# A change to a kernel

A Trainium2 kernel in Tile for eight cores. Each change is traced through the code before it is run; then its result is given, and at the end why.

## The inputs

From the reference program:

~~~python
kernel_name = 'mk_cond_resid_d4_seqx_r4_97d714'
~~~

The reference program's inputs, by name, type and shape, before any split over the cores:

~~~text
x: bfloat16 [2, 1024, 256]
cond_8: bfloat16 [2, 8]
L0_cond_skill_gate: bfloat16 [8, 256, 1024]
L0_cond_skill_up: bfloat16 [8, 256, 1024]
L0_cond_skill_down: bfloat16 [8, 1024, 256]
L0_cond_shared_gate: bfloat16 [256, 1024]
L0_cond_shared_up: bfloat16 [256, 1024]
L0_cond_shared_down: bfloat16 [1024, 256]
L1_cond_W_base: bfloat16 [256, 256]
L1_cond_b_base: bfloat16 [256]
L1_cond_As: bfloat16 [8, 16, 256]
L1_cond_Bs: bfloat16 [8, 256, 16]
L2_cond_weight: bfloat16 [8, 256, 256]
L2_cond_mask: bfloat16 [256, 256]
L2_cond_bias: bfloat16 [256]
L3_cond_weight: bfloat16 [8, 256, 256]
L3_cond_mask: bfloat16 [256, 256]
L3_cond_bias: bfloat16 [256]
~~~

## The kernel

This version passes the check below.

~~~python
import concourse.bass as bass
import concourse.tile as tile
from concourse import mybir
from concourse.libnrt import PhysicalAddress, get_dma_mask_from_physical, logical_to_physical_core_id
BF = mybir.dt.bfloat16
F32 = mybir.dt.float32
U32 = mybir.dt.uint32
ALU = mybir.AluOpType
ACT = mybir.ActivationFunctionType
ALL = ("core_a", "core_b", "hbm")
SUB = ("core_b", "hbm")
ENG = mybir.EngineType
def input_shard_spec():
    return {
        "x": ("core_a", SUB, None),
        "cond_8": ("core_a", None),
        "L2_cond_weight": (None, SUB, None),
        "L2_cond_mask": (SUB, None),
        "L3_cond_weight": (None, SUB, None),
        "L3_cond_mask": (SUB, None),
        "L3_cond_bias": (SUB,),
    }
class Route:
    def __init__(self, arm):
        self.arm = arm
        self.me = arm.logical % 8
        self.base = arm.logical - self.me
    def phys(self, rank):
        return logical_to_physical_core_id(self.base + rank, self.arm.node_id_4)
    def to(self, rank):
        dst = self.phys(rank)
        pa = PhysicalAddress.from_phys(dst, node_id=self.arm.node_id_4)
        mask = get_dma_mask_from_physical(self.arm.pa.phys, dst)
        return dict(pid=pa.pnc, routing_id=pa.rid, dma_engine_mask=mask)
    def arrivals(self, ranks):
        me = self.arm.pa.phys
        return sum(get_dma_mask_from_physical(self.phys(r), me).bit_count() for r in ranks)
def kernel(tc, ins, outs):
    nc = tc.nc
    out = outs[0]
    x, cond = ins["x"], ins["cond_8"]
    def dram(h, offset, ap):
        base = h[tuple(slice(None) for _ in h.shape)]
        return bass.AP(tensor=base.tensor, offset=base.offset + offset, ap=ap)
    from contextlib import ExitStack
    with ExitStack() as st:
        st.enter_context(tc.manual_schedule())
        cst = st.enter_context(tc.sbuf_pool(name="cst", bufs=1))
        wp = st.enter_context(tc.sbuf_pool(name="wp", bufs=1))
        hp = st.enter_context(tc.sbuf_pool(name="hp", bufs=3))
        pg = st.enter_context(tc.psum_pool(name="pg", bufs=2))
        pm = st.enter_context(tc.psum_pool(name="pm", bufs=1))
        pa = st.enter_context(tc.psum_pool(name="pa", bufs=1))
        a2 = cst.tile([128, 2, 256], BF, name="a2")
        mall = cst.tile([128, 4, 3, 64], BF, name="mall")
        pieces = ((0, 128), (128, 64), (192, 64))
        yall = [cst.tile([n, 8, 256], BF, name=f"yall{i}") for i, (_, n) in enumerate(pieces)]
        coll = tc.collective(
            replica_groups=[list(range(8))], shared_outs=[a2[:], mall[:]] + [y[:] for y in yall], sems=5
        )
        cc = st.enter_context(coll)
        s_a2, s_m, *s_y = cc.sems
        ident = cst.tile([128, 128], BF, name="ident")
        nc.gpsimd.memset(ident[:], 1.0)
        nc.gpsimd.affine_select(
            out=ident[:], in_=ident[:], compare_op=ALU.is_equal, fill=0.0, base=0,
            pattern=[[-1, 128]], channel_multiplier=1,
        )
        zero = cst.tile([128, 512], BF, name="zero")
        nc.vector.memset(zero[:], 0.0)
        warm = pm.tile([128, 512], F32, name="warm", tag="misc")
        def heat(n, cols=512):
            for _ in range(n):
                nc.tensor.matmul(warm[:, 0:cols], lhsT=zero[:, 0:128], rhs=zero[:, 0:cols], start=True, stop=True)
        heat(4)
        heat(1, 128)
        gate = [wp.tile([128, 2, 1024], BF, name=f"gate{m}") for m in range(3)]
        up = [wp.tile([128, 2, 1024], BF, name=f"up{m}") for m in range(3)]
        down = [wp.tile([128, 8, 256], BF, name=f"down{m}") for m in range(3)]
        def load_w(eng, t, s, lo, n):
            eng.dma_start(
                out=t[:, :, lo : lo + n], in_=s.rearrange("(p k) i -> p k i", k=2)[:, :, lo : lo + n]
            )
        def load_d(m, src, it, n):
            nc.sync.dma_start(
                out=down[m][:, it : it + n, :],
                in_=src.rearrange("(t p) h -> p t h", p=128)[:, it : it + n, :],
            )
        sg, su, sd = (ins["L0_cond_shared_" + n][:, :] for n in ("gate", "up", "down"))
        xs = cst.tile([128, 2, 256], BF, name="xs")
        nc.sync.dma_start(out=xs[:], in_=x[0, :, :].rearrange("(p j) h -> p j h", j=2))
        load_w(nc.scalar, gate[0], sg, 0, 256)
        load_w(nc.sync, up[0], su, 0, 256)
        load_w(nc.sync, gate[0], sg, 256, 256)
        load_w(nc.sync, up[0], su, 256, 256)
        load_w(nc.sync, gate[0], sg, 512, 512)
        load_w(nc.sync, up[0], su, 512, 512)
        load_d(0, sd, 0, 4)
        load_d(0, sd, 4, 4)
        gz = cst.tile([128, 1], BF, name="gz")
        nc.scalar.activation(out=gz[:], in_=zero[:, 0:1], func=ACT.Gelu_apprx_tanh)
        lg = cst.tile([128, 8], BF, name="lg")
        nc.gpsimd.dma_start(out=lg[:], in_=dram(cond, 0, [[0, 128], [1, 8]]))
        w2 = cst.tile([128, 2, 512], BF, name="w2")
        w3 = cst.tile([128, 2, 512], BF, name="w3")
        m2 = cst.tile([32, 512], BF, name="m2")
        m3 = cst.tile([128, 512], BF, name="m3")
        def load_cond(eng, t, n):
            for gh in range(2):
                eng.dma_start(
                    out=t[:, gh, :],
                    in_=ins[n][4 * gh : 4 * gh + 4, :, :].rearrange("g (o k) t -> (g o) (k t)", k=2),
                )
        load_cond(nc.gpsimd, w2, "L2_cond_weight")
        nc.gpsimd.dma_start(
            out=m2[:], in_=ins["L2_cond_mask"][:, :].rearrange("(o k) t -> o (k t)", k=2)
        )
        load_cond(nc.sync, w3, "L3_cond_weight")
        nc.sync.dma_start(
            out=m3[:], in_=dram(ins["L3_cond_mask"], 0, [[0, 4], [512, 32], [1, 512]])
        )
        ones = cst.tile([1, 128], BF, name="ones")
        nc.vector.memset(ones[:], 1.0)
        mine = cst.tile([128, 3, 64], BF, name="mine")
        nc.vector.memset(mine[:, 2], 0.0)
        eyes = cst.tile([128, 2, 64], BF, name="eyes")
        nc.vector.memset(eyes[:], 0.0)
        pid = nc.vector.partition_id()
        acc = [pa.tile([128, 2, n], F32, name=f"acc{i}") for i, (_, n) in enumerate(pieces)]
        xT = [cst.tile([128, 256], BF, name=f"xT{k}") for k in range(2)]
        for i, (c, n) in enumerate(pieces):
            for k in range(2):
                nc.tensor.matmul(
                    acc[i][:, k, :], lhsT=xs[:, c // 128, k::2], rhs=ident[:, c % 128 : c % 128 + n],
                    start=k == 0, stop=False, skip_group_check=True,
                )
        heat(1, 256)
        for i in (0, 1, 2):
            c, n = pieces[i]
            nc.vector.tensor_copy(out=xT[0][:, c : c + n], in_=acc[i][:, 0])
        for i in (1, 2, 0):
            c, n = pieces[i]
            nc.scalar.copy(out=xT[1][:, c : c + n], in_=acc[i][:, 1])
        for k in range(2):
            nc.vector.tensor_copy(out=eyes[:, k, k::2], in_=ident[:, bass.ds((pid % 4) * 32, 32)])
        X = mybir.AxisListType.X
        g4 = cst.tile([128, 4], F32, name="g4")
        sel = cst.tile([128, 32], F32, name="sel")
        e8 = cst.tile([128, 8], F32, name="e8")
        nc.vector.tensor_reduce(out=g4[:], in_=ident[:].rearrange("p (g o) -> p g o", g=4), axis=X, op=ALU.add)
        nc.vector.tensor_reduce(out=sel[:], in_=ident[:].rearrange("p (g o) -> p o g", g=4), axis=X, op=ALU.add)
        nc.vector.tensor_reduce(out=e8[:], in_=ident[:].rearrange("p (e r) -> p e r", e=8), axis=X, op=ALU.add)
        lgf = cst.tile([128, 8], F32, name="lgf")
        nc.vector.tensor_copy(out=lgf[:], in_=lg[:])
        lp = cst.tile([128, 2, 4], F32, name="lp")
        lps = cst.tile([128, 2], F32, name="lps")
        S = cst.tile([128, 2, 32], BF, name="S")
        nc.vector.tensor_tensor(
            out=lp[:], in0=lgf[:].rearrange("p (h g) -> p h g", h=2),
            in1=g4[:].unsqueeze(1).to_broadcast([128, 2, 4]), op=ALU.mult,
        )
        nc.vector.tensor_reduce(out=lps[:], in_=lp[:], axis=X, op=ALU.add)
        for gh in range(2):
            nc.vector.tensor_scalar(
                out=S[:, gh, :], in0=sel[:], scalar1=lps[:, gh : gh + 1], scalar2=None, op0=ALU.mult
            )
        top = cst.tile([128, 8], F32, name="top")
        nc.vector.max(out=top[:], in_=lgf[:])
        idx = cst.tile([128, 8], U32, name="idx")
        nc.vector.max_index(out=idx[:], in_max=top[:], in_values=lgf[:])
        dl = cst.tile([128, 1], F32, name="dl")
        nc.vector.tensor_sub(out=dl[:], in0=top[:, 0:1], in1=top[:, 1:2])
        wb = cst.tile([128, 2, 256], BF, name="wb")
        as_ = cst.tile([128, 256], BF, name="as_")
        b1 = cst.tile([128, 2], BF, name="b1")
        b2 = cst.tile([128, 2], BF, name="b2")
        b3 = cst.tile([1, 64], BF, name="b3")
        eds = []
        for m in (1, 2):
            e = nc.sync.value_load(idx[0:1, m - 1 : m], min_val=0, max_val=7)
            eg, eu, ed = (
                ins["L0_cond_skill_" + n][bass.ds(e, 1), :, :].rearrange("o a b -> (o a) b")
                for n in ("gate", "up", "down")
            )
            eds.append(ed)
            for lo in (0, 512):
                load_w(nc.sync, gate[m], eg, lo, 512)
                load_w(nc.sync, up[m], eu, lo, 512)
            if m == 1:
                nc.sync.dma_start(out=wb[:], in_=ins["L1_cond_W_base"][:, :].rearrange("(p k) c -> p k c", k=2))
                nc.sync.dma_start(out=as_[:], in_=ins["L1_cond_As"][:, :, :].rearrange("e r c -> (e r) c"))
                nc.sync.dma_start(out=b1[:], in_=ins["L1_cond_b_base"][:].rearrange("(p k) -> p k", k=2))
                nc.sync.dma_start(out=b2[:], in_=ins["L2_cond_bias"][:].rearrange("(p k) -> p k", k=2))
                nc.sync.dma_start(out=b3[:], in_=dram(ins["L3_cond_bias"], 0, [[0, 1], [1, 64]]))
        for m in (1, 2):
            load_d(m, eds[m - 1], 0, 4)
            load_d(m, eds[m - 1], 4, 4)
        ew = cst.tile([128, 2], F32, name="ew")
        hs = {}
        def gu(m, pr):
            g = pg.tile([128, 2, 256], F32, name="g", tag="g")
            u = pg.tile([128, 2, 256], F32, name="u", tag="u")
            for t, w in ((g, gate[m]), (u, up[m])):
                for i in range(2):
                    c = (2 * pr + i) * 128
                    for k in range(2):
                        nc.tensor.matmul(
                            t[:, i, :], lhsT=w[:, k, c : c + 128],
                            rhs=xT[k][:],
                            start=k == 0, stop=k == 1,
                        )
            ge = hp.tile([128, 2, 256], BF, name="ge")
            nc.scalar.activation(out=ge[:], in_=g[:], func=ACT.Gelu_apprx_tanh)
            h = hp.tile([128, 2, 256], BF, name="h", bufs=12)
            if m == 0:
                nc.vector.tensor_mul(out=h[:], in0=ge[:], in1=u[:])
            else:
                nc.vector.scalar_tensor_tensor(
                    out=h[:], in0=ge[:], scalar=ew[:, m - 1 : m], in1=u[:], op0=ALU.mult, op1=ALU.mult
                )
            hs[m, pr] = h
        def dn(m, pr, i):
            h = hs[m, pr]
            c, n = pieces[i]
            for t in range(2):
                for k in range(2):
                    nc.tensor.matmul(
                        acc[i][:, k, :], lhsT=down[m][:, 2 * pr + t, k::2], rhs=h[:, t, c : c + n],
                        start=False, stop=(m, pr, t) == (2, 3, 1), skip_group_check=True,
                    )
        def dns(m, pr):
            for i in range(3):
                dn(m, pr, i)
        gu(0, 0)
        gu(0, 1)
        th = cst.tile([128, 1], F32, name="th")
        nc.scalar.activation(out=th[:], in_=dl[:], func=ACT.Tanh, scale=0.5)
        nc.vector.tensor_scalar(out=ew[:, 0:1], in0=th[:], scalar1=0.5, scalar2=0.5, op0=ALU.mult, op1=ALU.add)
        nc.vector.tensor_scalar(out=ew[:, 1:2], in0=th[:], scalar1=-0.5, scalar2=0.5, op0=ALU.mult, op1=ALU.add)
        p2 = pm.tile([32, 512], F32, name="p2", tag="misc")
        for gh in range(2):
            nc.tensor.matmul(p2[:], lhsT=S[:, gh, :], rhs=w2[:, gh, :], start=gh == 0, stop=gh == 1)
        mine2 = cst.tile([32, 512], BF, name="mine2")
        nc.vector.tensor_mul(out=mine2[:], in0=p2[:], in1=m2[:])
        bs = cst.tile([128, 8, 2, 16], BF, name="bs")
        nc.gpsimd.dma_start(
            out=bs[:].rearrange("p e k r -> p e (k r)"),
            in_=ins["L1_cond_Bs"][:, :, :].rearrange("e (p k) r -> p e (k r)", k=2),
        )
        for arm in tc.SwitchCoreId([ENG.Pool], n=128):
            r = Route(arm)
            lo = 32 * (r.me % 4)
            for peer in range(4):
                cc.remote_dma(
                    a2[lo : lo + 32].rearrange("p k t -> p (k t)"), mine2[:],
                    remote_sem=s_a2, **r.to((r.me & 4) + peer),
                )
            cc.wait_inc(s_a2, r.arrivals([(r.me & 4) + q for q in range(4)]), acquire=[a2[:]])
        gu(0, 2)
        gu(0, 3)
        w3m = cst.tile([128, 2, 512], BF, name="w3m")
        for gh in range(2):
            nc.vector.tensor_mul(out=w3m[:, gh], in0=w3[:, gh], in1=m3[:])
        dns(0, 0)
        dns(0, 1)
        yl8 = cst.tile([128, 8], F32, name="yl8")
        yLf = cst.tile([128, 1], F32, name="yLf")
        nc.vector.scalar_tensor_tensor(out=yl8[:], in0=e8[:], scalar=2.0, in1=lgf[:], op0=ALU.mult, op1=ALU.mult)
        nc.vector.tensor_reduce(out=yLf[:], in_=yl8[:], axis=X, op=ALU.add)
        bsk = cst.tile([128, 2, 128], BF, name="bsk")
        nc.vector.tensor_copy(
            out=bsk[:].rearrange("p k (e r) -> p k e r", e=8), in_=bs[:].rearrange("p e k r -> p k e r")
        )
        p3 = pm.tile([128, 2, 2, 32], F32, name="p3", tag="misc")
        for k in range(2):
            for b in range(2):
                for gh in range(2):
                    nc.tensor.matmul(
                        p3[:, k, b, :], lhsT=w3m[:, gh, b * 256 + k : (b + 1) * 256 : 2], rhs=S[:, gh, :],
                        start=gh == 0, stop=gh == 1, skip_group_check=True,
                    )
        a3 = cst.tile([128, 2, 64], BF, name="a3")
        nc.vector.tensor_tensor(
            out=a3[:].rearrange("p k (o b) -> p k o b", b=2), in0=p3[:].rearrange("p k b o -> p k o b"),
            in1=eyes[:].rearrange("p k (o b) -> p k o b", b=2), op=ALU.add,
        )
        gu(1, 0)
        dns(0, 2)
        gu(1, 1)
        pp = pm.tile([128, 2, 64], F32, name="pp", tag="misc")
        for kk in range(2):
            for k in range(2):
                nc.tensor.matmul(
                    pp[:, kk, :], lhsT=a2[:, k, kk::2], rhs=a3[:, k, :], start=k == 0, stop=k == 1,
                    skip_group_check=True,
                )
        P = cst.tile([128, 2, 64], BF, name="P")
        nc.vector.tensor_tensor(out=P[:], in0=pp[:], in1=a3[:], op=ALU.add)
        dns(0, 3)
        gu(1, 2)
        pl = pm.tile([128, 64], F32, name="pl", tag="misc")
        for k in range(2):
            nc.tensor.matmul(pl[:], lhsT=bsk[:, k, :], rhs=P[:, k, :], start=k == 0, stop=k == 1)
        Ls = cst.tile([128, 64], BF, name="Ls")
        nc.vector.tensor_scalar(out=Ls[:], in0=pl[:], scalar1=yLf[:], scalar2=None, op0=ALU.mult)
        gu(1, 3)
        pM = pm.tile([128, 3, 64], F32, name="pM", tag="misc")
        for kk in range(2):
            for k in range(2):
                nc.tensor.matmul(
                    pM[:, kk, :], lhsT=wb[:, k, kk::2], rhs=P[:, k, :], start=k == 0, stop=False,
                    skip_group_check=True,
                )
            nc.tensor.matmul(pM[:, kk, :], lhsT=as_[:, kk::2], rhs=Ls[:], start=False, stop=True, skip_group_check=True)
        for n, (b, v) in enumerate(((b1, P), (b2, a3))):
            for k in range(2):
                nc.tensor.matmul(
                    pM[0:1, 2, :], lhsT=b[:, k : k + 1], rhs=v[:, k, :], start=n + k == 0, stop=n + k == 2,
                    skip_group_check=True,
                )
        nc.vector.tensor_tensor(out=mine[:, 0:2], in0=pM[:, 0:2], in1=P[:], op=ALU.add)
        nc.vector.tensor_tensor(out=mine[0:1, 2], in0=pM[0:1, 2], in1=b3[:], op=ALU.add)
        for arm in tc.SwitchCoreId([ENG.Pool], n=128):
            r = Route(arm)
            for peer in range(4):
                cc.remote_dma(mall[:, r.me % 4], mine[:], remote_sem=s_m, **r.to((r.me & 4) + peer))
            cc.wait_inc(s_m, r.arrivals([(r.me & 4) + q for q in range(4)]), acquire=[mall[:]])
        gu(2, 0)
        gu(2, 1)
        gu(2, 2)
        gu(2, 3)
        x1 = [[cst.tile([128, n], BF, name=f"x1_{i}_{k}") for k in range(2)] for i, (_, n) in enumerate(pieces)]
        def close(i):
            nc.vector.tensor_copy(out=x1[i][0][:], in_=acc[i][:, 0])
            nc.scalar.copy(out=x1[i][1][:], in_=acc[i][:, 1])
        def output(i):
            c, n = pieces[i]
            po = pg.tile([n, 4, 64], F32, name="po", tag="g")
            nc.tensor.matmul(po[:], lhsT=ones[:, 0:n], rhs=mall[0:1, :, 2, :], start=True, stop=False)
            for k in range(2):
                nc.tensor.matmul(po[:], lhsT=x1[i][k][:], rhs=mall[:, :, k, :], start=False, stop=k == 1)
            y = yall[i][:, 0, :].rearrange("p (s o) -> p s o", s=4)
            nc.vector.tensor_copy(out=y[:, 0:2], in_=po[:, 0:2])
            nc.scalar.copy(out=y[:, 2:4], in_=po[:, 2:4])
            for arm in tc.SwitchCoreId([ENG.Pool, ENG.SP], n=128):
                r = Route(arm)
                if r.me:
                    cc.remote_dma(yall[i][:, r.me], yall[i][:, 0], remote_sem=s_y[i], **r.to(0))
                else:
                    cc.wait_inc(s_y[i], r.arrivals(range(1, 8)), acquire=[yall[i][:, 1:8]])
                    nc.sync.dma_start(
                        out=dram(out, 256 * (c // 128) + 512 * (c % 128), [[512, n], [65536, 8], [1, 256]]),
                        in_=yall[i][:],
                    )
        def late(ms, i):
            for m in ms:
                for pr in range(4):
                    dn(m, pr, i)
        late((1, 2), 0)
        close(0)
        late((1,), 1)
        output(0)
        late((2,), 1)
        close(1)
        late((1,), 2)
        output(1)
        late((2,), 2)
        close(2)
        output(2)
~~~

## The check

Each version is built for the chip and then run in the instruction-level simulator with its race detector on. The run must end, and the outputs must be finite and agree with the reference within bounds. A version can fail by a data race, a semaphore race, a deadlock, NaN or inf, wrong values, a read of memory that it has not written, or a refusal by the build. The simulator fills memory that was never written with NaN and refuses most reads of bytes that still belong to an earlier tile. Tile gives a tile its slot at its first write; tiles of one tag take their slots in the order in which the code first writes them, while other ready work may be reordered; a deadlock over slots is found when the kernel is built.

## Change 1, to the kernel above

~~~diff
--- before.py
+++ after.py
@@ -56,10 +56,11 @@
         pieces = ((0, 128), (128, 64), (192, 64))
         yall = [cst.tile([n, 8, 256], BF, name=f"yall{i}") for i, (_, n) in enumerate(pieces)]
         coll = tc.collective(
-            replica_groups=[list(range(8))], shared_outs=[a2[:], mall[:]] + [y[:] for y in yall], sems=5
+            replica_groups=[list(range(8))], shared_outs=[a2[:], mall[:]] + [y[:] for y in yall], sems=8
         )
         cc = st.enter_context(coll)
-        s_a2, s_m, *s_y = cc.sems
+        s_a2, s_m = cc.sems[:2]
+        s_y, s_done = cc.sems[2:5], cc.sems[5:8]
         ident = cst.tile([128, 128], BF, name="ident")
         nc.gpsimd.memset(ident[:], 1.0)
         nc.gpsimd.affine_select(
@@ -101,35 +102,30 @@
         nc.scalar.activation(out=gz[:], in_=zero[:, 0:1], func=ACT.Gelu_apprx_tanh)
         lg = cst.tile([128, 8], BF, name="lg")
         nc.gpsimd.dma_start(out=lg[:], in_=dram(cond, 0, [[0, 128], [1, 8]]))
-        w2 = cst.tile([128, 2, 512], BF, name="w2")
-        w3 = cst.tile([128, 2, 512], BF, name="w3")
-        m2 = cst.tile([32, 512], BF, name="m2")
-        m3 = cst.tile([128, 512], BF, name="m3")
-        def load_cond(eng, t, n):
-            for gh in range(2):
-                eng.dma_start(
-                    out=t[:, gh, :],
-                    in_=ins[n][4 * gh : 4 * gh + 4, :, :].rearrange("g (o k) t -> (g o) (k t)", k=2),
-                )
-        load_cond(nc.gpsimd, w2, "L2_cond_weight")
-        nc.gpsimd.dma_start(
-            out=m2[:], in_=ins["L2_cond_mask"][:, :].rearrange("(o k) t -> o (k t)", k=2)
-        )
-        load_cond(nc.sync, w3, "L3_cond_weight")
-        nc.sync.dma_start(
-            out=m3[:], in_=dram(ins["L3_cond_mask"], 0, [[0, 4], [512, 32], [1, 512]])
-        )
+        w23 = cst.tile([128, 8, 256], BF, name="w23")
+        m23 = cst.tile([128, 256], BF, name="m23")
+        for k in range(2):
+            nc.gpsimd.dma_start(
+                out=w23[32 * k : 32 * k + 32],
+                in_=ins["L2_cond_weight"][:, :, :].rearrange("g (o k) t -> k o g t", k=2)[k],
+            )
+        nc.gpsimd.dma_start(out=w23[64:128], in_=ins["L3_cond_weight"][:, :, :].rearrange("g o t -> o g t"))
+        for k in range(2):
+            nc.gpsimd.dma_start(
+                out=m23[32 * k : 32 * k + 32],
+                in_=ins["L2_cond_mask"][:, :].rearrange("(o k) t -> k o t", k=2)[k],
+            )
+        nc.gpsimd.dma_start(out=m23[64:128], in_=ins["L3_cond_mask"][:, :])
         ones = cst.tile([1, 128], BF, name="ones")
         nc.vector.memset(ones[:], 1.0)
         mine = cst.tile([128, 3, 64], BF, name="mine")
-        nc.vector.memset(mine[:, 2], 0.0)
         eyes = cst.tile([128, 2, 64], BF, name="eyes")
         nc.vector.memset(eyes[:], 0.0)
         pid = nc.vector.partition_id()
         acc = [pa.tile([128, 2, n], F32, name=f"acc{i}") for i, (_, n) in enumerate(pieces)]
         xT = [cst.tile([128, 256], BF, name=f"xT{k}") for k in range(2)]
-        for i, (c, n) in enumerate(pieces):
-            for k in range(2):
+        for k in range(2):
+            for i, (c, n) in enumerate(pieces):
                 nc.tensor.matmul(
                     acc[i][:, k, :], lhsT=xs[:, c // 128, k::2], rhs=ident[:, c % 128 : c % 128 + n],
                     start=k == 0, stop=False, skip_group_check=True,
@@ -138,32 +134,16 @@
         for i in (0, 1, 2):
             c, n = pieces[i]
             nc.vector.tensor_copy(out=xT[0][:, c : c + n], in_=acc[i][:, 0])
-        for i in (1, 2, 0):
+        for i in (0, 1, 2):
             c, n = pieces[i]
             nc.scalar.copy(out=xT[1][:, c : c + n], in_=acc[i][:, 1])
         for k in range(2):
             nc.vector.tensor_copy(out=eyes[:, k, k::2], in_=ident[:, bass.ds((pid % 4) * 32, 32)])
         X = mybir.AxisListType.X
-        g4 = cst.tile([128, 4], F32, name="g4")
-        sel = cst.tile([128, 32], F32, name="sel")
         e8 = cst.tile([128, 8], F32, name="e8")
-        nc.vector.tensor_reduce(out=g4[:], in_=ident[:].rearrange("p (g o) -> p g o", g=4), axis=X, op=ALU.add)
-        nc.vector.tensor_reduce(out=sel[:], in_=ident[:].rearrange("p (g o) -> p o g", g=4), axis=X, op=ALU.add)
         nc.vector.tensor_reduce(out=e8[:], in_=ident[:].rearrange("p (e r) -> p e r", e=8), axis=X, op=ALU.add)
         lgf = cst.tile([128, 8], F32, name="lgf")
         nc.vector.tensor_copy(out=lgf[:], in_=lg[:])
-        lp = cst.tile([128, 2, 4], F32, name="lp")
-        lps = cst.tile([128, 2], F32, name="lps")
-        S = cst.tile([128, 2, 32], BF, name="S")
-        nc.vector.tensor_tensor(
-            out=lp[:], in0=lgf[:].rearrange("p (h g) -> p h g", h=2),
-            in1=g4[:].unsqueeze(1).to_broadcast([128, 2, 4]), op=ALU.mult,
-        )
-        nc.vector.tensor_reduce(out=lps[:], in_=lp[:], axis=X, op=ALU.add)
-        for gh in range(2):
-            nc.vector.tensor_scalar(
-                out=S[:, gh, :], in0=sel[:], scalar1=lps[:, gh : gh + 1], scalar2=None, op0=ALU.mult
-            )
         top = cst.tile([128, 8], F32, name="top")
         nc.vector.max(out=top[:], in_=lgf[:])
         idx = cst.tile([128, 8], U32, name="idx")
@@ -174,7 +154,7 @@
         as_ = cst.tile([128, 256], BF, name="as_")
         b1 = cst.tile([128, 2], BF, name="b1")
         b2 = cst.tile([128, 2], BF, name="b2")
-        b3 = cst.tile([1, 64], BF, name="b3")
+        b3 = cst.tile([128, 64], BF, name="b3")
         eds = []
         for m in (1, 2):
             e = nc.sync.value_load(idx[0:1, m - 1 : m], min_val=0, max_val=7)
@@ -191,7 +171,7 @@
                 nc.sync.dma_start(out=as_[:], in_=ins["L1_cond_As"][:, :, :].rearrange("e r c -> (e r) c"))
                 nc.sync.dma_start(out=b1[:], in_=ins["L1_cond_b_base"][:].rearrange("(p k) -> p k", k=2))
                 nc.sync.dma_start(out=b2[:], in_=ins["L2_cond_bias"][:].rearrange("(p k) -> p k", k=2))
-                nc.sync.dma_start(out=b3[:], in_=dram(ins["L3_cond_bias"], 0, [[0, 1], [1, 64]]))
+                nc.sync.dma_start(out=b3[:], in_=dram(ins["L3_cond_bias"], 0, [[0, 128], [1, 64]]))
         for m in (1, 2):
             load_d(m, eds[m - 1], 0, 4)
             load_d(m, eds[m - 1], 4, 4)
@@ -231,62 +211,73 @@
         def dns(m, pr):
             for i in range(3):
                 dn(m, pr, i)
+        ws = [cst.tile([128, 256], F32, name=f"ws{i}") for i in range(2)]
+        def group_sum(eng, i, g):
+            if g % 4 == 0:
+                eng.tensor_scalar(out=ws[i][:], in0=w23[:, g], scalar1=lgf[:, g : g + 1], scalar2=None, op0=ALU.mult)
+            else:
+                eng.scalar_tensor_tensor(
+                    out=ws[i][:], in0=w23[:, g], scalar=lgf[:, g : g + 1], in1=ws[i][:], op0=ALU.mult, op1=ALU.add
+                )
+        for g in range(4, 8):
+            group_sum(nc.gpsimd, 1, g)
         gu(0, 0)
         gu(0, 1)
         th = cst.tile([128, 1], F32, name="th")
         nc.scalar.activation(out=th[:], in_=dl[:], func=ACT.Tanh, scale=0.5)
         nc.vector.tensor_scalar(out=ew[:, 0:1], in0=th[:], scalar1=0.5, scalar2=0.5, op0=ALU.mult, op1=ALU.add)
         nc.vector.tensor_scalar(out=ew[:, 1:2], in0=th[:], scalar1=-0.5, scalar2=0.5, op0=ALU.mult, op1=ALU.add)
-        p2 = pm.tile([32, 512], F32, name="p2", tag="misc")
-        for gh in range(2):
-            nc.tensor.matmul(p2[:], lhsT=S[:, gh, :], rhs=w2[:, gh, :], start=gh == 0, stop=gh == 1)
-        mine2 = cst.tile([32, 512], BF, name="mine2")
-        nc.vector.tensor_mul(out=mine2[:], in0=p2[:], in1=m2[:])
+        for g in range(2):
+            group_sum(nc.vector, 0, g)
+        gu(0, 2)
+        for g in range(2, 4):
+            group_sum(nc.vector, 0, g)
+        gu(0, 3)
+        dns(0, 0)
+        dns(0, 1)
+        wm = cst.tile([128, 256], BF, name="wm")
+        nc.vector.tensor_add(out=ws[0][:], in0=ws[0][:], in1=ws[1][:])
+        nc.vector.tensor_mul(out=wm[:], in0=ws[0][:], in1=m23[:])
+        for arm in tc.SwitchCoreId([ENG.Pool], n=128):
+            r = Route(arm)
+            lo = 32 * (r.me % 4)
+            for peer in range(4):
+                for k in range(2):
+                    cc.remote_dma(
+                        a2[lo : lo + 32, k], wm[32 * k : 32 * k + 32],
+                        remote_sem=s_a2, **r.to((r.me & 4) + peer),
+                    )
+            cc.wait_inc(s_a2, 2 * r.arrivals([(r.me & 4) + q for q in range(4)]), acquire=[a2[:]])
         bs = cst.tile([128, 8, 2, 16], BF, name="bs")
         nc.gpsimd.dma_start(
             out=bs[:].rearrange("p e k r -> p e (k r)"),
             in_=ins["L1_cond_Bs"][:, :, :].rearrange("e (p k) r -> p e (k r)", k=2),
         )
-        for arm in tc.SwitchCoreId([ENG.Pool], n=128):
-            r = Route(arm)
-            lo = 32 * (r.me % 4)
-            for peer in range(4):
-                cc.remote_dma(
-                    a2[lo : lo + 32].rearrange("p k t -> p (k t)"), mine2[:],
-                    remote_sem=s_a2, **r.to((r.me & 4) + peer),
-                )
-            cc.wait_inc(s_a2, r.arrivals([(r.me & 4) + q for q in range(4)]), acquire=[a2[:]])
-        gu(0, 2)
-        gu(0, 3)
-        w3m = cst.tile([128, 2, 512], BF, name="w3m")
-        for gh in range(2):
-            nc.vector.tensor_mul(out=w3m[:, gh], in0=w3[:, gh], in1=m3[:])
-        dns(0, 0)
-        dns(0, 1)
+        dns(0, 2)
+        dns(0, 3)
+        gu(1, 0)
         yl8 = cst.tile([128, 8], F32, name="yl8")
         yLf = cst.tile([128, 1], F32, name="yLf")
         nc.vector.scalar_tensor_tensor(out=yl8[:], in0=e8[:], scalar=2.0, in1=lgf[:], op0=ALU.mult, op1=ALU.mult)
         nc.vector.tensor_reduce(out=yLf[:], in_=yl8[:], axis=X, op=ALU.add)
         bsk = cst.tile([128, 2, 128], BF, name="bsk")
-        nc.vector.tensor_copy(
+        nc.gpsimd.tensor_copy(
             out=bsk[:].rearrange("p k (e r) -> p k e r", e=8), in_=bs[:].rearrange("p e k r -> p k e r")
         )
-        p3 = pm.tile([128, 2, 2, 32], F32, name="p3", tag="misc")
-        for k in range(2):
-            for b in range(2):
-                for gh in range(2):
-                    nc.tensor.matmul(
-                        p3[:, k, b, :], lhsT=w3m[:, gh, b * 256 + k : (b + 1) * 256 : 2], rhs=S[:, gh, :],
-                        start=gh == 0, stop=gh == 1, skip_group_check=True,
-                    )
+        b1b = cst.tile([128, 2, 128], BF, name="b1b")
+        b2b = cst.tile([128, 2, 128], BF, name="b2b")
+        nc.gpsimd.tensor_copy(out=b1b[:], in_=b1[:].unsqueeze(2).to_broadcast([128, 2, 128]))
+        nc.gpsimd.tensor_copy(out=b2b[:], in_=b2[:].unsqueeze(2).to_broadcast([128, 2, 128]))
+        gu(1, 1)
+        p3 = pm.tile([128, 2, 64], F32, name="p3", tag="misc")
+        for k in range(2):
+            nc.tensor.matmul(
+                p3[:, k, :], lhsT=wm[64:128, k::2], rhs=ident[64:128, 64:128],
+                start=k == 0, stop=k == 1, skip_group_check=True,
+            )
         a3 = cst.tile([128, 2, 64], BF, name="a3")
-        nc.vector.tensor_tensor(
-            out=a3[:].rearrange("p k (o b) -> p k o b", b=2), in0=p3[:].rearrange("p k b o -> p k o b"),
-            in1=eyes[:].rearrange("p k (o b) -> p k o b", b=2), op=ALU.add,
-        )
-        gu(1, 0)
-        dns(0, 2)
-        gu(1, 1)
+        nc.vector.tensor_tensor(out=a3[:], in0=p3[:], in1=eyes[:], op=ALU.add)
+        gu(1, 2)
         pp = pm.tile([128, 2, 64], F32, name="pp", tag="misc")
         for kk in range(2):
             for k in range(2):
@@ -296,14 +287,13 @@
                 )
         P = cst.tile([128, 2, 64], BF, name="P")
         nc.vector.tensor_tensor(out=P[:], in0=pp[:], in1=a3[:], op=ALU.add)
-        dns(0, 3)
-        gu(1, 2)
+        gu(1, 3)
         pl = pm.tile([128, 64], F32, name="pl", tag="misc")
         for k in range(2):
             nc.tensor.matmul(pl[:], lhsT=bsk[:, k, :], rhs=P[:, k, :], start=k == 0, stop=k == 1)
         Ls = cst.tile([128, 64], BF, name="Ls")
         nc.vector.tensor_scalar(out=Ls[:], in0=pl[:], scalar1=yLf[:], scalar2=None, op0=ALU.mult)
-        gu(1, 3)
+        gu(2, 0)
         pM = pm.tile([128, 3, 64], F32, name="pM", tag="misc")
         for kk in range(2):
             for k in range(2):
@@ -312,40 +302,53 @@
                     skip_group_check=True,
                 )
             nc.tensor.matmul(pM[:, kk, :], lhsT=as_[:, kk::2], rhs=Ls[:], start=False, stop=True, skip_group_check=True)
-        for n, (b, v) in enumerate(((b1, P), (b2, a3))):
+        for n, (b, v) in enumerate(((b1b, P), (b2b, a3))):
             for k in range(2):
                 nc.tensor.matmul(
-                    pM[0:1, 2, :], lhsT=b[:, k : k + 1], rhs=v[:, k, :], start=n + k == 0, stop=n + k == 2,
+                    pM[:, 2, :], lhsT=b[:, k, :], rhs=v[:, k, :], start=n + k == 0, stop=n + k == 2,
                     skip_group_check=True,
                 )
         nc.vector.tensor_tensor(out=mine[:, 0:2], in0=pM[:, 0:2], in1=P[:], op=ALU.add)
-        nc.vector.tensor_tensor(out=mine[0:1, 2], in0=pM[0:1, 2], in1=b3[:], op=ALU.add)
+        nc.vector.tensor_tensor(out=mine[:, 2], in0=pM[:, 2], in1=b3[:], op=ALU.add)
         for arm in tc.SwitchCoreId([ENG.Pool], n=128):
             r = Route(arm)
             for peer in range(4):
                 cc.remote_dma(mall[:, r.me % 4], mine[:], remote_sem=s_m, **r.to((r.me & 4) + peer))
             cc.wait_inc(s_m, r.arrivals([(r.me & 4) + q for q in range(4)]), acquire=[mall[:]])
-        gu(2, 0)
         gu(2, 1)
         gu(2, 2)
         gu(2, 3)
-        x1 = [[cst.tile([128, n], BF, name=f"x1_{i}_{k}") for k in range(2)] for i, (_, n) in enumerate(pieces)]
+        x1 = [cst.tile([128, 2, n], BF, name=f"x1_{i}") for i, (_, n) in enumerate(pieces)]
         def close(i):
-            nc.vector.tensor_copy(out=x1[i][0][:], in_=acc[i][:, 0])
-            nc.scalar.copy(out=x1[i][1][:], in_=acc[i][:, 1])
+            nc.vector.tensor_copy(out=x1[i][:], in_=acc[i][:])
         def output(i):
             c, n = pieces[i]
-            po = pg.tile([n, 4, 64], F32, name="po", tag="g")
-            nc.tensor.matmul(po[:], lhsT=ones[:, 0:n], rhs=mall[0:1, :, 2, :], start=True, stop=False)
-            for k in range(2):
-                nc.tensor.matmul(po[:], lhsT=x1[i][k][:], rhs=mall[:, :, k, :], start=False, stop=k == 1)
             y = yall[i][:, 0, :].rearrange("p (s o) -> p s o", s=4)
-            nc.vector.tensor_copy(out=y[:, 0:2], in_=po[:, 0:2])
-            nc.scalar.copy(out=y[:, 2:4], in_=po[:, 2:4])
+            if i < 2:
+                po = pg.tile([n, 4, 64], F32, name="po", tag="g")
+                for k in range(2):
+                    nc.tensor.matmul(po[:], lhsT=x1[i][:, k], rhs=mall[:, :, k, :], start=k == 0, stop=k == 1)
+                nc.vector.tensor_tensor(out=y, in0=po[:], in1=mall[0:n, :, 2, :], op=ALU.add)
+            else:
+                half = [pg.tile([n, 2, 64], F32, name="po" + t, tag=t) for t in ("g", "u")]
+                for h in range(2):
+                    nc.tensor.matmul(
+                        half[h][:], lhsT=ones[:, 0:n], rhs=mall[0:1, 2 * h : 2 * h + 2, 2, :], start=True, stop=False
+                    )
+                for h in range(2):
+                    for k in range(2):
+                        nc.tensor.matmul(
+                            half[h][:], lhsT=x1[i][:, k], rhs=mall[:, 2 * h : 2 * h + 2, k, :], start=False, stop=k == 1
+                        )
+                nc.scalar.copy(out=y[:, 0:2], in_=half[0][:])
+                nc.vector.tensor_copy(out=y[:, 2:4], in_=half[1][:])
             for arm in tc.SwitchCoreId([ENG.Pool, ENG.SP], n=128):
                 r = Route(arm)
                 if r.me:
-                    cc.remote_dma(yall[i][:, r.me], yall[i][:, 0], remote_sem=s_y[i], **r.to(0))
+                    to = r.to(0)
+                    cc.remote_dma(
+                        yall[i][:, r.me], yall[i][:, 0], remote_sem=s_y[i], local_sem=s_done[i], **to
+                    )
                 else:
                     cc.wait_inc(s_y[i], r.arrivals(range(1, 8)), acquire=[yall[i][:, 1:8]])
                     nc.sync.dma_start(
@@ -367,3 +370,11 @@
         late((2,), 2)
         close(2)
         output(2)
+        for arm in tc.SwitchCoreId([ENG.Pool], n=128):
+            r = Route(arm)
+            if r.me:
+                for i in range(3):
+                    cc.wait_inc(
+                        s_done[i], r.to(0)["dma_engine_mask"].bit_count(), acquire_for_writing=[yall[i][:, 0]],
+                        block_collective=True,
+                    )
~~~

### Trace

1. The hunks, in order.
 - Collective: `sems=5` becomes 8, split into `s_a2`, `s_m`, three `s_y`, three `s_done`.
 - Loads: w2, w3, m2, m3 become `w23` [128,8,256] and `m23` [128,256], all on the gpsimd queue. The memset of `mine[:, 2]` goes.
 - acc transposes: the loops swap to k outer. The scalar copy order becomes 0,1,2.
 - g4, sel, lp, lps, S go. `b3` grows to 128 partitions.
 - `ws[0]`, `ws[1]`, `group_sum` and `wm` are new. p2, mine2 and w3m go. The a2 exchange sends two pieces per peer.
 - `bsk` moves to gpsimd; `b1b`, `b2b` are new; p3 is [128,2,64]; the gu/dns order shifts.
 - The bias row of pM and mine now covers 128 partitions.
 - `x1[i]` is one tile; piece 2 uses tags g and u; the y send gains `local_sem`; a last Pool switch waits on `s_done`.

2. Does each removed name still have a reader? S was read by p2 and p3; w2 and m2 by p2 and mine2; w3 and m3 by w3m; g4 and sel by lp and S. All those readers are removed or rewritten. `ident`, `lgf`, `e8`, `ones` and `eyes` keep their writers.

3. Are all rows of w23 written? For k=0, partitions 0..31 hold L2 rows 0,2,..,62; for k=1, partitions 32..63 hold rows 1,3,..,63; `w23[64:128]` holds the 64 L3 rows. The old split of 4 groups times 32 into 128 partitions confirms 64 rows each. m23 follows the same layout: the old m3 pattern of 32 rows of 512 equals 64 by 256. No unwritten row remains.

4. Is the weighted sum the same? Pool takes g=4 with `tensor_scalar` (4 % 4 == 0 initialises ws[1]), then 5,6,7 add. VectorE takes g=0 as initialiser, then 1, then 2,3. `ws[0]` plus `ws[1]` is the sum over eight groups of logit times weight, which S with p2 gave before. `lgf` is written by VectorE earlier in the code than any use. The in-place `in1=ws[i]` on Pool reads the same partitions, so each core reads only its own writes; the Trainium skill's GPSIMD page limits its stale-read warning to partitions written by a different core. All Pool operands are in SBUF, so its lack of PSUM access is respected. That page does not list `scalar_tensor_tensor` for Pool, nor exclude it; this stays a small build risk.

5. Does the a2 exchange count correctly? Each peer sends `wm[32 * k : 32 * k + 32]` to `a2[lo : lo + 32, k]`, k=0,1: shapes [32,256] on both sides. For me=5, lo=32 and the peers are 4..7. a2 row lo+o, slot k gets L2 row 2o+k, as mine2 did. Each of four senders issues two DMAs under one mask, and the wait is `2 * r.arrivals(...)`. It needs every increment, so no subset meets it. wm has one writer and is not rewritten.

6. Can the delayed exchange block in a cycle? wm needs VectorE work through gu(0,3) and Pool's ws[1], and none of it reads a2. Each core sends before its wait. Pool then loads bs and makes bsk, b1b and b2b; b1 and b2 come from the sync queue, whose `value_load` needs idx from early VectorE work. PE meets pp only after gu(1,2), and nothing in the chain to wm is behind pp. No cycle.

7. Do the swapped acc loops lose data? For k=0 the starts touch three separate banks; k=1 writes with start False where the bits were just cleared, so it overwrites. The three copies on each engine follow all six matmuls in the code. VectorE and ScalarE now visit the banks in the same sequence, which raises a possible bank collision; Tile serialises two engines on one bank within a tensor, so ScalarE follows VectorE on each acc.

8. p3: lhsT `wm[64:128, k::2]` is [64,128], rhs `ident[64:128, 64:128]` is the 64 identity, both starting at partition 64. p3[c,k,o] = wm[64+o, 2c+k]. k=0 starts the bank and k=1 overwrites at cleared bits. The old a3 column 2o+b held row 2o+b, so the direct add with `eyes` is the same layout.
 The misc slot order is warm, p3, pp, pl, pM, each with its VectorE read before the next is first written; warm has no reader. PE between p3 and pp runs gu(1,2), whose readers are ScalarE and VectorE after a3. This closes.

9. pM: `pM[:, 2, :]` starts after both kk groups have ended. The start clears bits over the bank in all quadrants, but not data, and no later matmul accumulates into kk 0 or 1. n+k runs 0,1,1,2, so one start and one stop. b1b repeats b1 over 128 columns, so every output row holds the bias row that row 0 held before. b3 is loaded with step 0 over 128 partitions. `mine[:, 0:2]` and `mine[:, 2]` now write the whole tile, so the removed memset leaves no NaN.

10. Output, pieces 0 and 1: po [n,4,64], two matmuls with start at k=0, then y = po + `mall[0:n, :, 2, :]`, rows valid for every n since all 128 bias rows travel. Piece 2 has two [64,2,64] tiles in tags g and u. The ones matmul of K=1 starts each bank, then two accumulate. ScalarE reads half[0] and VectorE half[1], separate banks. x1 is [128,2,n], matching acc[i].
 Banks: pg 2 tags times 2 = 4, misc 1, acc 3, total 8. Tag u is last used by gu(2,3), whose reader comes earlier on VectorE; no slot is held by a later instruction. h has 12 slots for 12 tiles, so moving dns and gu around cannot exhaust them.

11. Do the `s_done` waits match? Each non-zero core sends once per piece with `local_sem=s_done[i]`, and one wait per semaphore asks for `r.to(0)["dma_engine_mask"].bit_count()`, the mask of that send. The receiver counts the same way, one per engine bit. How `local_sem` increments and what `block_collective` does lie in unseen code; if each engine posts one, the wait is met exactly, after the data has been read. Core 0 has no send and no wait, so nothing hangs there.

12. In-place or cross-quadrant hazards on VectorE: `ws[0]` with `ws[1]`, m23, mall[0:n] and lgf all start at partition 0, so no two SBUF inputs start in different quadrants. y's second input is SBUF and the first is PSUM, within the one-PSUM-input limit.

13. Weighing: no certain fault was found. The riskiest new access is the two-part a2 exchange, closed by `cc.wait_inc(s_a2, 2 * r.arrivals(` . Remaining doubts are the Pool `scalar_tensor_tensor` at build and the increment of `local_sem`. The forecast is that the version ends with correct values.

Verdict before the run: it passes the check (chance of passing: 77 in 100).

### Result

The version was refused by the build.

~~~text
ValueError: I-245: Engine Pool is invalid for TensorScalarPtr instruction. Must be DVE. A scalar_tensor_tensor runs only on the Vector engine (DVE), and the compiler refuses the program. Use nc.vector.scalar_tensor_tensor
~~~

## Trying a fix

Steps 4 and 13 left this open as a build risk; the message settles it. It says that Pool is invalid for TensorScalarPtr and that a `scalar_tensor_tensor` runs only on the Vector engine. The change's `group_sum(nc.gpsimd, 1, g)` runs for g = 4..7: g=4 takes `tensor_scalar`, while g=5, 6 and 7 call `eng.scalar_tensor_tensor` on Pool. The other calls of `group_sum` and of `scalar_tensor_tensor` already use `nc.vector`. The repair can supply an allowed engine for three accumulating steps. Moving the loop to `nc.vector` does so and also takes the g=4 `tensor_scalar` with its pointer scalar off Pool, in case that form is refused too. The two partial sums, `wm` and both exchanges stay.

~~~diff
--- before.py
+++ after.py
@@ -221,5 +221,5 @@
                 )
         for g in range(4, 8):
-            group_sum(nc.gpsimd, 1, g)
+            group_sum(nc.vector, 1, g)
         gu(0, 0)
         gu(0, 1)
~~~

All eight `group_sum` steps now run on VectorE with the operands already used for g = 0..3, so the refusal is gone and the sum is unchanged. VectorE waits for the `w23` loads before the first `h`, but those loads need nothing from it, so no cycle arises. No space is added. The main remaining risk is a fault hidden so far, above all the `local_sem` count against the `s_done` waits. Chance of passing: 77 in 100.

The patched version passed the check.

The run confirms that with `group_sum(nc.vector, 1, g)` the build accepts the version and the check passes; it was not run on a chip. The patch cures the fault for the check. It gives up the split of the sum between Pool and VectorE. The g=4 `tensor_scalar` left Pool too, so its legality there stays untested. The loop could also stand after `gu(0, 1)`, beside the other half; that placement was not run.

## Why change 1 failed

The deciding rule comes from the message: `scalar_tensor_tensor` is an instruction of VectorE alone, wherever its operands lie. Before the change each such call was written as `nc.vector.scalar_tensor_tensor`, and the weighted sum was made by TensorE from `S`, so no helper could pass the instruction to another engine.

On a chip. The build refuses this version, so no program exists and nothing reaches a chip.

The trace in hindsight. Step 4 went wrong in its weighing. It met the deciding call and wrote that "this stays a small build risk". Two tests were passed, SBUF operands and cores reading their own writes, and neither says that the instruction exists on Pool. Step 13 carried the doubt forward but forecast a pass. Its other doubt, the increment of `local_sem`, did not fail in the run of the patched version.

The printed code gave a hint: in the version before the change, Pool's compute is only `memset` and `affine_select`. That is a warning, not proof; the engine rule itself had to be known.

Step 7 says the bits "were just cleared" for k=1. More exactly, the k=0 start clears the bank's bits and sets those of its own columns; k=1 writes the other columns and overwrites. Step 6 treated the exchange wait as a blocking wait; `cc.wait_inc` only declares a count there, and later reads of a2 wait. Its conclusion of no cycle is unaffected.

To carry over. When a helper takes the engine as an argument and a change passes `nc.gpsimd`, check for every branch that Pool has that instruction at all; `scalar_tensor_tensor` belongs to VectorE only, and SBUF operands do not make it legal on Pool.
